# A change to a kernel

A Trainium2 kernel in Tile for eight cores. Each change is traced through the code before it is run; then its result is given, and at the end why.

## The inputs

From the reference program:

~~~python
kernel_name = 'mk_flamingo_gated_d1_seqx_r2_db0393'
~~~

The reference program's inputs, by name, type and shape, before any split over the cores:

~~~text
x: bfloat16 [16, 256, 512]
ctx_1024: bfloat16 [16, 256, 512]
g_xattn: bfloat16 [1]
g_ffn: bfloat16 [1]
L0_xattn_igate_w: bfloat16 [8, 1536]
L0_xattn_igate_b: bfloat16 [8]
L0_xattn_fgate_w: bfloat16 [8, 1536]
L0_xattn_fgate_b: bfloat16 [8]
L0_xattn_ln_scale: bfloat16 [512]
L0_ffn_router_w: bfloat16 [16, 512]
L0_ffn_expert_gate: bfloat16 [16, 512, 256]
L0_ffn_expert_up: bfloat16 [16, 512, 256]
L0_ffn_expert_down: bfloat16 [16, 256, 512]
L0_ffn_shared_gate: bfloat16 [512, 512]
L0_ffn_shared_up: bfloat16 [512, 512]
L0_ffn_shared_down: bfloat16 [512, 512]
~~~

## The kernel

This version passes the check below.

~~~python
from concourse import mybir
import concourse.bass as bass
from concourse.libnrt import PhysicalAddress, get_dma_mask_from_physical, logical_to_physical_core_id
F32 = mybir.dt.float32
F32R = mybir.dt.float32r
BF = mybir.dt.bfloat16
U32 = mybir.dt.uint32
ALU = mybir.AluOpType
ACTF = mybir.ActivationFunctionType
P = 128
D = 512
NH = 8
DH = 64
E = 16
CAP = 64
SL = E * CAP
def input_shard_spec():
    c = ("core_a", "core_b", "hbm")
    return {"x": (c, None, None), "ctx_1024": (c, None, None)}
def kernel(tc, ins, outs):
    nc = tc.nc
    V, S, G, T, SP = nc.vector, nc.scalar, nc.gpsimd, nc.tensor, nc.sync
    out = outs[0]
    ins = {k: v[tuple(slice(None) for _ in v.shape)] for k, v in ins.items()}
    from contextlib import ExitStack
    with ExitStack() as st:
        cp = st.enter_context(tc.sbuf_pool(name="const", bufs=1))
        wp = st.enter_context(tc.sbuf_pool(name="wts", bufs=1))
        pp = st.enter_context(tc.sbuf_pool(name="pers", bufs=1))
        k2 = st.enter_context(tc.sbuf_pool(name="work2", bufs=2))
        wr = st.enter_context(tc.sbuf_pool(name="wrot", bufs=5))
        t3 = st.enter_context(tc.sbuf_pool(name="t3", bufs=8))
        dmp = st.enter_context(tc.sbuf_pool(name="dmp", bufs=11))
        k3 = st.enter_context(tc.sbuf_pool(name="work3", bufs=4))
        k1 = st.enter_context(tc.sbuf_pool(name="work1", bufs=1))
        k4 = st.enter_context(tc.sbuf_pool(name="work4", bufs=4))
        psA = st.enter_context(tc.psum_pool(name="psA", bufs=6))
        psO = st.enter_context(tc.psum_pool(name="psO", bufs=1))
        blk = tc.block(schedule_with_timeline_sim=True)
        blk.__enter__()
        S.preload_act_table_set("natural_log_exp_and_others")
        def bank(dt=F32):
            n = 512 if dt != BF else 1024
            return psA.tile([P, n], dt, name="bk", tag="bk")
        xs = [pp.tile([P, 2, D], BF, name=f"x{b}") for b in range(2)]
        cs_ = [pp.tile([P, 2, D], BF, name=f"c{b}") for b in range(2)]
        graw = k4.tile([16, 3 * D], BF, name="graw", tag="graw", bufs=1)
        rraw = k4.tile([16, D], BF, name="rraw", tag="rraw", bufs=1)
        gbias = cp.tile([P, 16], BF, name="gbias")
        gg = cp.tile([P, 2], BF, name="gg")
        lnsc = k4.tile([P, D], BF, name="lnsc", tag="lnsc", bufs=1)
        def ldx(q, b, i):
            q.dma_start(out=xs[b][:, i, :], in_=ins["x"][b, i * P:(i + 1) * P, :])
        ldx(SP, 0, 0)
        S.dma_start(out=cs_[0][:], in_=ins["ctx_1024"][0].rearrange("(n p) d -> p n d", p=P))
        ldx(SP, 0, 1)
        S.dma_start(out=graw[0:8, :], in_=ins["L0_xattn_igate_w"])
        SP.dma_start(out=graw[8:16, :], in_=ins["L0_xattn_fgate_w"])
        SP.dma_start(out=xs[1][:], in_=ins["x"][1].rearrange("(n p) d -> p n d", p=P))
        SP.dma_start(out=cs_[1][:], in_=ins["ctx_1024"][1].rearrange("(n p) d -> p n d", p=P))
        SP.dma_start(out=gbias[:, 0:8], in_=ins["L0_xattn_igate_b"].unsqueeze(0).broadcast_to([P, 8]))
        SP.dma_start(out=gbias[:, 8:16], in_=ins["L0_xattn_fgate_b"].unsqueeze(0).broadcast_to([P, 8]))
        SP.dma_start(out=rraw[:], in_=ins["L0_ffn_router_w"])
        SP.dma_start(out=lnsc[:], in_=ins["L0_xattn_ln_scale"].unsqueeze(0).broadcast_to([P, D]))
        SP.dma_start(out=gg[:, 0:1], in_=ins["g_xattn"].unsqueeze(0).broadcast_to([P, 1]))
        SP.dma_start(out=gg[:, 1:2], in_=ins["g_ffn"].unsqueeze(0).broadcast_to([P, 1]))
        wsg = wp.tile([P, 4, D], BF, name="wsg")
        wsu = wp.tile([P, 4, D], BF, name="wsu")
        wsd = wp.tile([P, 4, D], BF, name="wsd")
        SP.dma_start(out=wsg[:], in_=ins["L0_ffn_shared_gate"].rearrange("(k p) i -> p k i", p=P))
        SP.dma_start(out=wsu[:], in_=ins["L0_ffn_shared_up"].rearrange("(k p) i -> p k i", p=P))
        def load_pair(pr):
            e = pr * 2
            tg = wr.tile([P, 2, 4, 256], BF, name="weg", tag="weg")
            tu = wr.tile([P, 2, 4, 256], BF, name="weu", tag="weu")
            td = wr.tile([P, 2, 2, D], BF, name="wed", tag="wed")
            SP.dma_start(out=tg[:], in_=ins["L0_ffn_expert_gate"][e:e + 2].rearrange("e (k p) i -> p e k i", p=P))
            SP.dma_start(out=tu[:], in_=ins["L0_ffn_expert_up"][e:e + 2].rearrange("e (k p) i -> p e k i", p=P))
            SP.dma_start(out=td[:], in_=ins["L0_ffn_expert_down"][e:e + 2].rearrange("e (k p) i -> p e k i", p=P))
            return tg, tu, td
        wpair = {pr: load_pair(pr) for pr in range(5)}
        SP.dma_start(out=wsd[:], in_=ins["L0_ffn_shared_down"].rearrange("(k p) i -> p k i", p=P))
        onesf = cp.tile([P, P], F32, name="onesf")
        V.memset(onesf[:], 1.0)
        idf = cp.tile([P, P], F32, name="idf")
        G.affine_select(out=idf[:], in_=onesf[:], pattern=[[1, P]], compare_op=ALU.is_equal, fill=0.0, base=0, channel_multiplier=-1)
        idb = cp.tile([P, P], BF, name="idb")
        V.tensor_copy(out=idb[:], in_=idf[:])
        mhalf = cp.tile([P, 2], F32, name="mhalf")
        V.memset(mhalf[:], -0.5)
        epsc = cp.tile([P, 2], F32, name="epsc")
        V.memset(epsc[:, 0:1], 1e-5)
        V.memset(epsc[:, 1:2], -2.0794415416798357)
        pm1 = cp.tile([P, NH, 2], F32, name="pm1")
        V.memset(pm1[:], -1.0)
        V.memset(pm1[:, :, 0:1], 1.0)
        onesb = cp.tile([P, P], BF, name="onesb")
        V.memset(onesb[:], 1.0)
        mneg = cp.tile([P, P], BF, name="mneg")
        V.memset(mneg[:], 0.0)
        zer = cp.tile([96, 256], F32, name="zer")
        V.memset(zer[:], 0.0)
        trif = cp.tile([P, P], F32, name="trif")
        G.affine_select(out=trif[:], in_=onesf[:], pattern=[[1, P]], compare_op=ALU.is_ge, fill=0.0, base=0, channel_multiplier=-1)
        sel8 = cp.tile([96, NH], F32, name="sel8")
        V.tensor_tensor(out=sel8[:], in0=idf[0:96, 0:8], in1=idf[0:96, 32:40], op=ALU.add)
        V.tensor_tensor(out=sel8[:], in0=sel8[:], in1=idf[0:96, 64:72], op=ALU.add)
        sel = cp.tile([96, NH, P], BF, name="sel")
        S.mul(out=sel[:], in_=sel8[:].unsqueeze(2).broadcast_to([96, NH, P]), mul=-1.0)
        aps = [pp.tile([P, 2, 3, 32], F32, name=f"ap{b}") for b in range(2)]
        for b in range(2):
            V.memset(aps[b][:], 0.0)
        G.affine_select(out=mneg[:], in_=mneg[:], pattern=[[1, P]], compare_op=ALU.is_ge, fill=-1e30, base=0, channel_multiplier=-1)
        trib = cp.tile([P, P], BF, name="trib")
        io16 = cp.tile([P, E], F32, name="io16")
        iot = cp.tile([P, CAP, E], BF, name="iot")
        wT = cp.tile([P, 12, 16], BF, name="wT")
        pw = bank(BF)
        for c in range(12):
            T.transpose(pw[:, c * 16:c * 16 + 16], graw[:, c * P:(c + 1) * P], idb[0:16, 0:16])
        V.tensor_scalar(out=wT[:, 0:4].rearrange("p a b -> p (a b)"), in0=pw[:, 0:64], scalar1=8.0, scalar2=None, op0=ALU.mult)
        V.tensor_copy(out=wT[:, 4:12].rearrange("p a b -> p (a b)"), in_=pw[:, 64:192])
        wrT = cp.tile([P, 4, 16], BF, name="wrT")
        tg2 = cp.tile([P, 2], F32, name="tg2")
        scx = cp.tile([P, D], F32, name="scx")
        def late_consts():
            G.affine_select(out=trib[:], in_=onesb[:], pattern=[[1, P]], compare_op=ALU.is_ge, fill=0.0, base=-1, channel_multiplier=-1)
            G.iota(iot[:], pattern=[[1, CAP], [0, E]], base=1, channel_multiplier=0, allow_small_or_imprecise_dtypes=True)
            G.iota(io16[:], pattern=[[1, E]], base=0, channel_multiplier=0, allow_small_or_imprecise_dtypes=True)
            pw = bank(BF)
            for c in range(4):
                T.transpose(pw[:, c * 16:c * 16 + 16], rraw[:, c * P:(c + 1) * P], idb[0:16, 0:16])
            V.tensor_copy(out=wrT[:].rearrange("p a b -> p (a b)"), in_=pw[:, 0:64])
            S.activation(out=tg2[:], in_=gg[:], func=ACTF.Exp, scale=2.0)
            V.tensor_scalar_add(out=tg2[:], in0=tg2[:], scalar1=1.0)
            V.reciprocal(out=tg2[:], in_=tg2[:])
            V.tensor_scalar(out=tg2[:], in0=tg2[:], scalar1=-2.0, scalar2=1.0, op0=ALU.mult, op1=ALU.add)
            V.tensor_scalar(out=scx[:], in0=lnsc[:], scalar1=tg2[:, 0:1], scalar2=None, op0=ALU.mult)
        def rstd2(mv, act, sixteen=False):
            rs = k4.tile([P, 2], F32, name="rs", tag="rs")
            if act:
                S.activation(out=rs[:], in_=mv[:, :, 1], func=ACTF.Ln, bias=epsc[:, 0:1])
                S.activation(out=rs[:], in_=rs[:], func=ACTF.Exp, scale=-0.5, bias=epsc[:, 1:2] if sixteen else 0.0)
            else:
                V.tensor_scalar(out=rs[:], in0=mv[:, :, 1], scalar1=1e-5, scalar2=None, op0=ALU.add)
                G.tensor_tensor(out=rs[:], in0=rs[:], in1=mhalf[:], op=ALU.pow)
            return rs
        def stats(srcs):
            mv = k4.tile([P, 2, 2], F32, name="mv", tag="mv")
            for i, s in enumerate(srcs):
                stt = k4.tile([P, 6], F32, name="bst", tag="bst")
                V.bn_stats(out=stt[:], in_=s)
                V.bn_aggr(out=mv[:, i, :], in_=stt[:])
            return mv
        st_ = [dict() for _ in range(2)]
        def stage1(b):
            d = st_[b]
            qh = t3.tile([P, 4, 256], BF, name="qh", tag="t3")
            ql = t3.tile([P, 4, 256], BF, name="ql", tag="t3")
            kT = t3.tile([P, 4, 256], BF, name="kT", tag="t3")
            va = pp.tile([P, 2, NH, 66], F32R, name=f"va{b}")
            gt = pp.tile([P, 2, 16], F32, name=f"gt{b}")
            d.update(qh=qh, ql=ql, kT=kT, va=va, gt=gt)
            mv = stats([xs[b][:, i, :] for i in range(2)])
            rs = rstd2(mv, True, True)
            for i in range(2):
                tsl = slice(i * P, (i + 1) * P)
                pk = bank(BF)
                for c in range(4):
                    T.transpose(pk[:, c * P:(c + 1) * P], cs_[b][:, i, c * P:(c + 1) * P], idb[:])
                S.copy(out=kT[:, :, tsl], in_=pk[:, 0:512].rearrange("p (c t) -> p c t", c=4))
            yield
            for i in range(2):
                tsl = slice(i * P, (i + 1) * P)
                q32 = k4.tile([P, D], F32, name="q32", tag="w512")
                V.tensor_scalar(out=q32[:], in0=xs[b][:, i, :], scalar1=mv[:, i, 0:1], scalar2=rs[:, i:i + 1], op0=ALU.subtract, op1=ALU.mult)
                pt = bank()
                for c in range(4):
                    T.transpose(pt[:, c * P:(c + 1) * P], q32[:, c * P:(c + 1) * P], idf[:])
                S.copy(out=qh[:, :, tsl], in_=pt[:].rearrange("p (c t) -> p c t", c=4))
                V.tensor_tensor(out=ql[:, :, tsl], in0=pt[:].rearrange("p (c t) -> p c t", c=4), in1=qh[:, :, tsl], op=ALU.subtract)
                yield
            pg = bank()
            for i in range(2):
                tsl = slice(i * P, (i + 1) * P)
                n = 0
                for (l, w0) in ((kT, 4), (kT, 8), (qh, 0), (ql, 0)):
                    for c in range(4):
                        T.matmul(pg[:, i * 16:i * 16 + 16], lhsT=l[:, c, tsl], rhs=wT[:, w0 + c, :], start=(n == 0), stop=(n == 15))
                        n += 1
            V.tensor_tensor(out=gt[:], in0=pg[:, 0:32].rearrange("p (i g) -> p i g", i=2), in1=gbias[:].unsqueeze(1).broadcast_to([P, 2, 16]), op=ALU.add)
            for i in range(2):
                G.tensor_copy(out=va[:, i, :, 0:64], in_=cs_[b][:, i, :].rearrange("p (h d) -> p h d", h=NH))
                G.tensor_copy(out=va[:, i, :, 64:66], in_=pm1[:])
            yield
        def stage2(b):
            d = st_[b]
            gt = d["gt"]
            f = gt[:, :, 8:16]
            ab = k2.tile([P, 2, 8], F32, name="ab", tag="ab")
            S.activation(out=ab[:], in_=f, func=ACTF.Abs)
            S.activation(out=ab[:], in_=ab[:], func=ACTF.Exp, scale=-1.0)
            S.activation(out=ab[:], in_=ab[:], func=ACTF.Ln, bias=1.0)
            lf = k2.tile([P, 2, 8], F32, name="lf", tag="lf")
            V.scalar_tensor_tensor(out=lf[:], in0=f, scalar=0.0, in1=ab[:], op0=ALU.min, op1=ALU.subtract)
            yield
            pc = bank()
            T.matmul(pc[:, 0:8], lhsT=trif[:], rhs=lf[:, 0, :], start=True, stop=True)
            T.matmul(pc[:, 8:16], lhsT=onesf[:], rhs=lf[:, 0, :], start=True, stop=False)
            T.matmul(pc[:, 8:16], lhsT=trif[:], rhs=lf[:, 1, :], start=False, stop=True)
            csb = k2.tile([P, 2, 8], F32, name="csb", tag="csb")
            ap = aps[b]
            for i in range(2):
                V.tensor_tensor(out=ap[:, i, :, 0:8], in0=gt[:, i, 0:8].unsqueeze(1).broadcast_to([P, 3, 8]),
                                in1=pc[:, i * 8:i * 8 + 8].unsqueeze(1).broadcast_to([P, 3, 8]), op=ALU.subtract)
            pa = bank()
            for i in range(2):
                T.transpose(pa[0:96, i * P:(i + 1) * P], ap[:, i].rearrange("p g h -> p (g h)"), idf[:])
            V.tensor_copy(out=csb[:], in_=pc[:, 0:16].rearrange("p (i h) -> p i h", i=2))
            yield
            M = k1.tile([96, 256], F32, name="M", tag="M")
            V.tensor_tensor_scan(out=M[:], data0=zer[:], data1=pa[0:96, 0:256], initial=-3e38, op0=ALU.add, op1=ALU.max)
            Ms = pp.tile([96, 256], BF, name=f"Ms{b}")
            r1 = k1.tile([96, 256], F32, name="r1", tag="r1")
            hb = k1.tile([96, 256], BF, name="hb", tag="hb")
            hb2 = k1.tile([96, 256], BF, name="hb2", tag="hb2")
            V.tensor_copy(out=hb[:], in_=M[:])
            S.copy(out=Ms[0:32], in_=M[0:32])
            V.tensor_tensor(out=r1[:], in0=M[:], in1=hb[:], op=ALU.subtract)
            S.copy(out=Ms[32:64], in_=r1[32:64])
            V.tensor_copy(out=hb2[64:96], in_=r1[64:96])
            V.tensor_tensor(out=Ms[64:96], in0=r1[64:96], in1=hb2[64:96], op=ALU.subtract)
            d.update(Ms=Ms, ap=ap, Dm=[None] * NH)
            yield
            pm = bank()
            for i in range(2):
                T.transpose(pm[:, i * 8:i * 8 + 8], M[0:8, i * P:(i + 1) * P], idf[0:8, 0:8])
            emx = pp.tile([P, 2, 8], F32, name=f"emx{b}")
            V.tensor_tensor(out=csb[:], in0=csb[:], in1=pm[:, 0:16].rearrange("p (i h) -> p i h", i=2), op=ALU.add)
            S.activation(out=emx[:], in_=csb[:], func=ACTF.Exp, scale=-1.0)
            V.tensor_scalar_add(out=emx[:], in0=emx[:], scalar1=1e-6)
            d.update(emx=emx)
            yield
        def dmat(b, h):
            d = st_[b]
            Ms, ap = d["Ms"], d["ap"]
            Dh = dmp.tile([P, 384], F32, name="Dm", tag="Dm")
            pb = bank()
            T.matmul(pb[:, 0:256], lhsT=sel[:, h, :], rhs=Ms[:, 0:256], start=True, stop=False)
            T.matmul(pb[:, 256:384], lhsT=sel[:, h, :], rhs=Ms[:, 128:256], start=False, stop=False)
            T.matmul(pb[:, 0:128], lhsT=idb[:], rhs=mneg[:], start=False, stop=False)
            T.matmul(pb[:, 256:384], lhsT=idb[:], rhs=mneg[:], start=False, stop=True)
            S.activation(out=Dh[:, 0:256], in_=pb[:, 0:256], func=ACTF.Exp, bias=ap[:, 0, 0, h:h + 1])
            S.activation(out=Dh[:, 256:384], in_=pb[:, 256:384], func=ACTF.Exp, bias=ap[:, 1, 0, h:h + 1])
            d["Dm"][h] = Dh
        def dmats(b):
            for h in range(NH):
                dmat(b, h)
                yield
        def stage3(b, early=False):
            d = st_[b]
            qh, ql, kT, va, emx = (d[k] for k in ("qh", "ql", "kT", "va", "emx"))
            hn = [k4.tile([P, NH, DH], F32, name="hn", tag="w512") for i in range(2)]
            bst = [k4.tile([P, 2, 6], F32, name="bsth", tag="bsth") for i in range(2)]
            for g in range(2):
                o = psO.tile([P, 2, 512], F32, name="po", tag="po")
                for pr in range(2):
                    hs = [g * 4 + pr * 2, g * 4 + pr * 2 + 1]
                    c = hs[0] // 2
                    sc = [bank(), bank()]
                    for (q, fl) in ((qh, 0), (ql, 1)):
                        for s, p0 in ((sc[0], 0), (sc[1], 64)):
                            ps = slice(p0, p0 + 64)
                            T.matmul(s[:, 0:256], lhsT=kT[ps, c, 0:128], rhs=q[ps, c, :], start=(fl == 0), stop=(fl == 1))
                    for (q, fl) in ((qh, 0), (ql, 1)):
                        for s, p0 in ((sc[0], 0), (sc[1], 64)):
                            ps = slice(p0, p0 + 64)
                            T.matmul(s[:, 256:384], lhsT=kT[ps, c, 128:256], rhs=q[ps, c, 128:256], start=(fl == 0), stop=(fl == 1))
                    if not early:
                        dmat(b, hs[0])
                        dmat(b, hs[1])
                    for j, h in enumerate(hs):
                        C = k3.tile([P, 384], F32R, name="C", tag="C")
                        V.tensor_tensor(out=C[:], in0=sc[j][:, 0:384], in1=d["Dm"][h][:], op=ALU.mult)
                        os = slice((h % 4) * 66, (h % 4) * 66 + 66)
                        T.matmul(o[:, 0, os], lhsT=C[:, 0:128], rhs=va[:, 0, h, :], start=True, stop=True)
                        T.matmul(o[:, 1, os], lhsT=C[:, 128:256], rhs=va[:, 0, h, :], start=True, stop=False)
                        T.matmul(o[:, 1, os], lhsT=C[:, 256:384], rhs=va[:, 1, h, :], start=False, stop=True)
                        yield
                ov = o[:, :, 0:264].rearrange("p i (h d) -> p i h d", h=4)
                den = k4.tile([P, 2, 4], F32, name="den", tag="den")
                V.scalar_tensor_tensor(out=den[:], in0=ov[:, :, :, 64], scalar=1e-6, in1=emx[:, :, g * 4:g * 4 + 4], op0=ALU.add, op1=ALU.max)
                V.scalar_tensor_tensor(out=den[:], in0=ov[:, :, :, 65], scalar=1e-6, in1=den[:], op0=ALU.add, op1=ALU.max)
                V.reciprocal(out=den[:], in_=den[:])
                for i in range(2):
                    V.tensor_tensor(out=hn[i][:, g * 4:g * 4 + 4, :], in0=ov[:, i, :, 0:64], in1=den[:, i].unsqueeze(2).broadcast_to([P, 4, 64]), op=ALU.mult)
                for i in range(2):
                    V.bn_stats(out=bst[i][:, g, :], in_=hn[i][:, g * 4:g * 4 + 4, :].rearrange("p h d -> p (h d)"))
                yield
            d["x1"] = [pp.tile([P, D], F32, name=f"x1{b}{i}") for i in range(2)]
            hf = [hn[i][:].rearrange("p h d -> p (h d)") for i in range(2)]
            mv = k4.tile([P, 2, 2], F32, name="mv", tag="mv")
            for i in range(2):
                V.bn_aggr(out=mv[:, i, :], in_=bst[i][:])
            rs = rstd2(mv, b == 0)
            for i in range(2):
                V.scalar_tensor_tensor(out=hf[i], in0=hf[i], scalar=mv[:, i, 0:1], in1=scx[:], op0=ALU.subtract, op1=ALU.mult)
            yield
            for i in range(2):
                V.scalar_tensor_tensor(out=d["x1"][i][:], in0=hf[i], scalar=rs[:, i:i + 1], in1=xs[b][:, i, :], op0=ALU.mult, op1=ALU.add)
            yield
        def stage4(b):
            d = st_[b]
            xh = t3.tile([P, 4, 256], BF, name="xh", tag="t3")
            xl = t3.tile([P, 4, 256], BF, name="xl", tag="t3")
            xnb = [pp.tile([P, D], BF, name=f"xnb{b}{i}") for i in range(2)]
            Pm = [k2.tile([P, CAP, E], BF, name="Pm", tag="Pm") for i in range(2)]
            Pw = [k2.tile([P, E, CAP], BF, name="Pw", tag="Pw") for i in range(2)]
            d.update(xh=xh, xnb=xnb, Pm=Pm, Pw=Pw)
            mv = stats([d["x1"][i][:] for i in range(2)])
            rs = rstd2(mv, b == 0)
            yield
            for i in range(2):
                tsl = slice(i * P, (i + 1) * P)
                xn = k4.tile([P, D], F32, name="xn", tag="w512")
                V.tensor_scalar(out=xn[:], in0=d["x1"][i][:], scalar1=mv[:, i, 0:1], scalar2=rs[:, i:i + 1], op0=ALU.subtract, op1=ALU.mult)
                G.tensor_copy(out=xnb[i][:], in_=xn[:])
                pt = bank()
                for c in range(4):
                    T.transpose(pt[:, c * P:(c + 1) * P], xn[:, c * P:(c + 1) * P], idf[:])
                S.copy(out=xh[:, :, tsl], in_=pt[:].rearrange("p (c t) -> p c t", c=4))
                V.tensor_tensor(out=xl[:, :, tsl], in0=pt[:].rearrange("p (c t) -> p c t", c=4), in1=xh[:, :, tsl], op=ALU.subtract)
                yield
            pl = bank()
            for i in range(2):
                tsl = slice(i * P, (i + 1) * P)
                n = 0
                for l in (xh, xl):
                    for c in range(4):
                        T.matmul(pl[:, i * 16:i * 16 + 16], lhsT=l[:, c, tsl], rhs=wrT[:, c, :], start=(n == 0), stop=(n == 7))
                        n += 1
            lg = k2.tile([P, 2, E], F32, name="lg", tag="lg")
            V.tensor_copy(out=lg[:], in_=pl[:, 0:32].rearrange("p (i e) -> p i e", i=2))
            mx = k2.tile([P, 2, 8], F32, name="mx", tag="mx")
            ix = k2.tile([P, 2, 8], U32, name="ix", tag="ix")
            for i in range(2):
                V.max_with_indices(out_max=mx[:, i], out_indices=ix[:, i], in_=lg[:, i])
            ixf = k2.tile([P, 2, 2], F32, name="ixf", tag="ixf")
            V.tensor_copy(out=ixf[:], in_=ix[:, :, 0:2])
            oh = k2.tile([P, 2, 2, E], BF, name="oh", tag="oh")
            V.tensor_tensor(out=oh[:].rearrange("p i k e -> p (i k) e"), in0=io16[:].unsqueeze(1).broadcast_to([P, 4, E]),
                            in1=ixf[:].rearrange("p i k -> p (i k)").unsqueeze(2).broadcast_to([P, 4, E]), op=ALU.is_equal)
            Mk = k2.tile([P, 2, E], BF, name="Mk", tag="Mk")
            V.tensor_tensor(out=Mk[:], in0=oh[:, :, 0], in1=oh[:, :, 1], op=ALU.add)
            pr = bank()
            T.matmul(pr[:, 0:16], lhsT=trib[:], rhs=Mk[:, 0, :], start=True, stop=True)
            T.matmul(pr[:, 16:32], lhsT=onesb[:], rhs=Mk[:, 0, :], start=True, stop=False)
            T.matmul(pr[:, 16:32], lhsT=trib[:], rhs=Mk[:, 1, :], start=False, stop=True)
            df = k2.tile([P, 2], F32, name="df", tag="df")
            V.tensor_tensor(out=df[:], in0=mx[:, :, 0], in1=mx[:, :, 1], op=ALU.subtract)
            S.activation(out=df[:], in_=df[:], func=ACTF.Tanh, scale=0.5)
            pos = k2.tile([P, 2, E], BF, name="pos", tag="pos")
            V.scalar_tensor_tensor(out=pos[:], in0=pr[:, 0:32].rearrange("p (i e) -> p i e", i=2), scalar=1.0, in1=Mk[:], op0=ALU.add, op1=ALU.mult)
            for i in range(2):
                V.tensor_tensor(out=Pm[i][:], in0=iot[:],
                                in1=pos[:, i].unsqueeze(1).broadcast_to([P, CAP, E]), op=ALU.is_equal)
            yield
            w1 = k2.tile([P, 2, 2], F32, name="w1", tag="w1")
            V.tensor_scalar(out=w1[:, :, 0], in0=df[:], scalar1=0.5, scalar2=0.5, op0=ALU.mult, op1=ALU.add)
            V.tensor_scalar(out=w1[:, :, 1], in0=df[:], scalar1=-0.5, scalar2=0.5, op0=ALU.mult, op1=ALU.add)
            wo = k2.tile([P, 2, 2, E], F32, name="wo", tag="wo")
            V.tensor_tensor(out=wo[:].rearrange("p i k e -> p (i k) e"), in0=oh[:].rearrange("p i k e -> p (i k) e"),
                            in1=w1[:].rearrange("p i k -> p (i k)").unsqueeze(2).broadcast_to([P, 4, E]), op=ALU.mult)
            wg = k2.tile([P, 2, E], BF, name="wg", tag="wg")
            V.tensor_tensor(out=wg[:], in0=wo[:, :, 0], in1=wo[:, :, 1], op=ALU.add)
            for i in range(2):
                G.tensor_tensor(out=Pw[i][:].rearrange("p e s -> p s e"), in0=Pm[i][:], in1=wg[:, i].unsqueeze(1).broadcast_to([P, CAP, E]), op=ALU.mult)
            yield
        def shared_up(b):
            d = st_[b]
            xh = d["xh"]
            ash = t3.tile([P, 4, 256], BF, name="ash", tag="t3")
            d["ash"] = ash
            for c0 in range(0, 4):
                gu = bank()
                for j, w in enumerate((wsg, wsu)):
                    for k in range(4):
                        T.matmul(gu[:, j * 256:(j + 1) * 256], lhsT=w[:, k, c0 * P:(c0 + 1) * P], rhs=xh[:, k, :], start=(k == 0), stop=(k == 3))
                sg = k4.tile([P, 256], BF, name="sg", tag="sg")
                S.activation(out=sg[:], in_=gu[:, 0:256], func=ACTF.Silu)
                V.tensor_tensor(out=ash[:, c0, :], in0=sg[:], in1=gu[:, 256:512], op=ALU.mult)
                yield
        def stage5(b, mine, order, evac):
            d = st_[b]
            xnb, Pm, Pw, ash = (d[k] for k in ("xnb", "Pm", "Pw", "ash"))
            xg = pp.tile([P, 4, SL], BF, name="xg", tag="xg")
            n = 0
            for s in range(2):
                for c in range(4):
                    pd = bank()
                    for i in range(2):
                        T.matmul(pd[:].rearrange("p (e s) -> p e s", e=8), lhsT=xnb[i][:, c * P:(c + 1) * P], rhs=Pm[i][:].rearrange("p s e -> p e s")[:, s * 8:(s + 1) * 8, :], start=(i == 0), stop=(i == 1))
                    evac(n)(out=xg[:, c, s * 512:(s + 1) * 512], in_=pd[:])
                    n += 1
                    yield
            Gt = pp.tile([P, 2, 8, P], BF, name="Gt", tag="Gt")
            y = pp.tile([P, 8, D], BF, name="y", tag="y")
            def gate_up(pr):
                tgw, tuw, tdw = wpair[pr]
                gu = bank()
                for j, w in enumerate((tgw, tuw)):
                    for e2 in range(2):
                        e = pr * 2 + e2
                        for c in range(2):
                            o0 = j * 256 + e2 * 128 + c * 64
                            for k in range(4):
                                T.matmul(gu[:, o0:o0 + 64], lhsT=w[:, e2, k, c * P:(c + 1) * P], rhs=xg[:, k, e * CAP:(e + 1) * CAP], start=(k == 0), stop=(k == 3))
                sg = k4.tile([P, 256], BF, name="sg", tag="sg")
                S.activation(out=sg[:], in_=gu[:, 0:256], func=ACTF.Silu)
                aT = k4.tile([P, 2, 2, 64], BF, name="aT", tag="aT")
                V.tensor_tensor(out=aT[:].rearrange("p a b c -> p (a b c)"), in0=sg[:], in1=gu[:, 256:512], op=ALU.mult)
                return aT
            def down(pr, aT, n):
                tdw = wpair[pr][2]
                py = bank()
                for c in range(2):
                    for e2 in range(2):
                        T.matmul(py[e2 * 64:(e2 + 1) * 64, :], lhsT=aT[:, e2, c, :], rhs=tdw[:, e2, c, :], start=(c == 0), stop=(c == 1))
                evac(n)(out=y[:, pr, :], in_=py[:])
            groups = [order[i:i + 2] for i in range(0, 8, 2)]
            prev = None
            for gi, gr in enumerate(groups):
                cur = []
                for pr in gr:
                    cur.append((pr, gate_up(pr)))
                    yield
                if gi == 1:
                    for i in range(2):
                        pg = bank(BF)
                        for c in range(8):
                            T.transpose(pg[:, c * P:(c + 1) * P], Pw[i][:].rearrange("p e s -> p (e s)")[:, c * P:(c + 1) * P], idb[:])
                        (S.copy if i else V.tensor_copy)(out=Gt[:, i].rearrange("p c t -> p (c t)"), in_=pg[:])
                        yield
                for n, (pr, aT) in enumerate(prev or []):
                    down(pr, aT, n)
                    yield
                prev = cur
            for n, (pr, aT) in enumerate(prev):
                down(pr, aT, n)
                yield
            for i in range(2):
                o = bank()
                for c in range(4):
                    T.matmul(o[:], lhsT=ash[:, c, i * P:(i + 1) * P], rhs=wsd[:, c, :], start=(c == 0), stop=False)
                for n, c in enumerate(order):
                    T.matmul(o[:], lhsT=Gt[:, i, c, :], rhs=y[:, c, :], start=False, stop=(n == 7))
                V.scalar_tensor_tensor(out=mine[:, i, :], in0=o[:], scalar=tg2[:, 1:2], in1=d["x1"][i][:], op0=ALU.mult, op1=ALU.add)
                yield
        def chain(*gs):
            for g in gs:
                yield from g
        def run(*gs):
            for g in gs:
                for _ in g:
                    pass
        def weave(a, na, b, nb):
            a, b = iter(a), iter(b)
            la = lb = True
            while la or lb:
                for _ in range(na):
                    if la:
                        la = next(a, a) is not a
                for _ in range(nb):
                    if lb:
                        lb = next(b, b) is not b
        mines = [pp.tile([P, 2, D], BF, name=f"mine{b}") for b in range(2)]
        alt = lambda n: (V.tensor_copy if n % 2 else S.copy)
        onA = lambda n: S.copy
        def lz(f, *a):
            yield from f(*a)
        def late():
            late_consts()
            yield
        run(stage1(0))
        weave(stage2(0), 1, lz(stage1, 1), 1)
        weave(stage3(0), 2, chain(late(), lz(stage2, 1)), 1)
        weave(stage4(0), 1, lz(dmats, 1), 2)
        def loads(prs):
            t = {}
            for pr in prs:
                e = pr * 2
                tg = wr.tile([P, 2, 4, 256], BF, name="weg", tag="weg")
                tu = wr.tile([P, 2, 4, 256], BF, name="weu", tag="weu")
                SP.dma_start(out=tg[:], in_=ins["L0_ffn_expert_gate"][e:e + 2].rearrange("e (k p) i -> p e k i", p=P))
                SP.dma_start(out=tu[:], in_=ins["L0_ffn_expert_up"][e:e + 2].rearrange("e (k p) i -> p e k i", p=P))
                t[pr] = (tg, tu)
            for pr in prs:
                e = pr * 2
                td = wr.tile([P, 2, 2, D], BF, name="wed", tag="wed")
                SP.dma_start(out=td[:], in_=ins["L0_ffn_expert_down"][e:e + 2].rearrange("e (k p) i -> p e k i", p=P))
                wpair[pr] = t[pr] + (td,)
        def weave2(a, b, counts):
            b = iter(b)
            for j, _ in enumerate(a):
                for _ in range(counts[j] if j < len(counts) else counts[-1]):
                    next(b, None)
            for _ in b:
                pass
        loads((5, 6, 7))
        weave2(chain(lz(stage3, 1, True), lz(stage4, 1)), chain(lz(shared_up, 0), lz(stage5, 0, mines[0], list(range(8)), onA)), [1] * 10 + [2, 3, 4, 3, 3, 4])
        loads((0, 1, 2))
        run(shared_up(1), stage5(1, mines[1], [3, 4, 5, 6, 7, 0, 1, 2], alt))
        blk.__exit__(None, None, None)
        ev = nc.dram_tensor("evbuf", [2, 8, P, 2 * D], BF, kind="Internal")
        phys = lambda l, nd: PhysicalAddress.from_phys(logical_to_physical_core_id(l, nd, trn_type="TRN2"))
        with tc.collective(replica_groups=[list(range(8))], shared_outs=[ev[b] for b in range(2)], sems=2) as cc:
            for b in range(2):
                mf = mines[b][:].rearrange("p n d -> p (n d)")
                for arm in tc.SwitchCoreId([mybir.EngineType.Pool, mybir.EngineType.SP], n=512):
                    rank = arm.logical % 8
                    base = arm.logical - rank
                    nd = arm.node_id_4
                    dst = logical_to_physical_core_id(base % 128, nd, trn_type="TRN2")
                    if rank:
                        pa = PhysicalAddress.from_phys(dst)
                        mask = get_dma_mask_from_physical(arm.pa.phys, dst)
                        cc.remote_dma(ev[b, rank], mf, remote_sem=cc.sems[b], pid=pa.pnc, routing_id=arm.pa.rid, dma_engine_mask=mask)
                    else:
                        cc.wait_entry_barrier(synchronizes=[ev[b]])
                        tot = 0
                        for r in range(1, 8):
                            src = logical_to_physical_core_id(base % 128 + r, nd, trn_type="TRN2")
                            tot += bin(get_dma_mask_from_physical(src, dst)).count("1")
                        cc.wait_inc(cc.sems[b], tot, acquire=[ev[b]])
                        SP.dma_start(out=out[b].rearrange("(n p) d -> p n d", p=P), in_=mines[b][:])
                        for r in range(1, 8):
                            SP.dma_start(out=out[2 * r + b].rearrange("(n p) d -> p n d", p=P), in_=ev[b, r].rearrange("p (n d) -> p n d", n=2))
~~~

## The check

Each version is built for the chip and then run in the instruction-level simulator with its race detector on. The run must end, and the outputs must be finite and agree with the reference within bounds. A version can fail by a data race, a semaphore race, a deadlock, NaN or inf, wrong values, a read of memory that it has not written, or a refusal by the build. The simulator fills memory that was never written with NaN and refuses most reads of bytes that still belong to an earlier tile. Tile gives a tile its slot at its first write; tiles of one tag take their slots in the order in which the code first writes them, while other ready work may be reordered; a deadlock over slots is found when the kernel is built.

## Change 1, to the kernel above

~~~diff
--- before.py
+++ after.py
@@ -153,6 +153,8 @@
                 V.bn_aggr(out=mv[:, i, :], in_=stt[:])
             return mv
         st_ = [dict() for _ in range(2)]
+        cmax = pp.tile([P, 2], F32, name="cmax")
+        cint = pp.tile([1, 1], mybir.dt.int32, name="cint")
         def stage1(b):
             d = st_[b]
             qh = t3.tile([P, 4, 256], BF, name="qh", tag="t3")
@@ -356,26 +358,81 @@
             T.matmul(pr[:, 0:16], lhsT=trib[:], rhs=Mk[:, 0, :], start=True, stop=True)
             T.matmul(pr[:, 16:32], lhsT=onesb[:], rhs=Mk[:, 0, :], start=True, stop=False)
             T.matmul(pr[:, 16:32], lhsT=trib[:], rhs=Mk[:, 1, :], start=False, stop=True)
+            T.matmul(pr[:, 32:48], lhsT=onesb[:], rhs=Mk[:, 0, :], start=True, stop=False)
+            T.matmul(pr[:, 32:48], lhsT=onesb[:], rhs=Mk[:, 1, :], start=False, stop=True)
             df = k2.tile([P, 2], F32, name="df", tag="df")
             V.tensor_tensor(out=df[:], in0=mx[:, :, 0], in1=mx[:, :, 1], op=ALU.subtract)
             S.activation(out=df[:], in_=df[:], func=ACTF.Tanh, scale=0.5)
-            pos = k2.tile([P, 2, E], BF, name="pos", tag="pos")
+            pos = pp.tile([P, 2, E], BF, name=f"pos{b}")
             V.scalar_tensor_tensor(out=pos[:], in0=pr[:, 0:32].rearrange("p (i e) -> p i e", i=2), scalar=1.0, in1=Mk[:], op0=ALU.add, op1=ALU.mult)
             for i in range(2):
                 V.tensor_tensor(out=Pm[i][:], in0=iot[:],
                                 in1=pos[:, i].unsqueeze(1).broadcast_to([P, CAP, E]), op=ALU.is_equal)
             yield
+            V.reduce_max(out=cmax[:, b:b + 1], in_=pr[:, 32:48], axis=mybir.AxisListType.X)
             w1 = k2.tile([P, 2, 2], F32, name="w1", tag="w1")
             V.tensor_scalar(out=w1[:, :, 0], in0=df[:], scalar1=0.5, scalar2=0.5, op0=ALU.mult, op1=ALU.add)
             V.tensor_scalar(out=w1[:, :, 1], in0=df[:], scalar1=-0.5, scalar2=0.5, op0=ALU.mult, op1=ALU.add)
             wo = k2.tile([P, 2, 2, E], F32, name="wo", tag="wo")
             V.tensor_tensor(out=wo[:].rearrange("p i k e -> p (i k) e"), in0=oh[:].rearrange("p i k e -> p (i k) e"),
                             in1=w1[:].rearrange("p i k -> p (i k)").unsqueeze(2).broadcast_to([P, 4, E]), op=ALU.mult)
-            wg = k2.tile([P, 2, E], BF, name="wg", tag="wg")
+            wg = pp.tile([P, 2, E], BF, name=f"wg{b}")
+            d.update(pos=pos, wg=wg)
             V.tensor_tensor(out=wg[:], in0=wo[:, :, 0], in1=wo[:, :, 1], op=ALU.add)
             for i in range(2):
                 G.tensor_tensor(out=Pw[i][:].rearrange("p e s -> p s e"), in0=Pm[i][:], in1=wg[:, i].unsqueeze(1).broadcast_to([P, CAP, E]), op=ALU.mult)
             yield
+        def extra_round(b):
+            d = st_[b]
+            xnb, pos, wg = d["xnb"], d["pos"], d["wg"]
+            Pm = [k2.tile([P, CAP, E], BF, name="Pm", tag="Pm") for i in range(2)]
+            Pw = [k2.tile([P, E, CAP], BF, name="Pw", tag="Pw") for i in range(2)]
+            V.tensor_scalar(out=pos[:], in0=pos[:], scalar1=float(-CAP), scalar2=None, op0=ALU.add)
+            for i in range(2):
+                V.tensor_tensor(out=Pm[i][:], in0=iot[:], in1=pos[:, i].unsqueeze(1).broadcast_to([P, CAP, E]), op=ALU.is_equal)
+                V.tensor_tensor(out=Pw[i][:].rearrange("p e s -> p s e"), in0=Pm[i][:], in1=wg[:, i].unsqueeze(1).broadcast_to([P, CAP, E]), op=ALU.mult)
+            xg = pp.tile([P, 4, SL], BF, name="xg", tag="xg")
+            Gt = pp.tile([P, 2, 8, P], BF, name="Gt", tag="Gt")
+            y = pp.tile([P, 8, D], BF, name="y", tag="y")
+            for s in range(2):
+                for c in range(4):
+                    pd = bank()
+                    for i in range(2):
+                        T.matmul(pd[:].rearrange("p (e s) -> p e s", e=8), lhsT=xnb[i][:, c * P:(c + 1) * P], rhs=Pm[i][:].rearrange("p s e -> p e s")[:, s * 8:(s + 1) * 8, :], start=(i == 0), stop=(i == 1))
+                    V.tensor_copy(out=xg[:, c, s * 512:(s + 1) * 512], in_=pd[:])
+            for i in range(2):
+                pg = bank(BF)
+                for c in range(8):
+                    T.transpose(pg[:, c * P:(c + 1) * P], Pw[i][:].rearrange("p e s -> p (e s)")[:, c * P:(c + 1) * P], idb[:])
+                V.tensor_copy(out=Gt[:, i].rearrange("p c t -> p (c t)"), in_=pg[:])
+            for e in range(E):
+                tg = t3.tile([P, 4, 256], BF, name="xtg", tag="t3")
+                tu = t3.tile([P, 4, 256], BF, name="xtu", tag="t3")
+                td = t3.tile([P, 2, D], BF, name="xtd", tag="t3")
+                SP.dma_start(out=tg[:], in_=ins["L0_ffn_expert_gate"][e].rearrange("(k p) i -> p k i", p=P))
+                SP.dma_start(out=tu[:], in_=ins["L0_ffn_expert_up"][e].rearrange("(k p) i -> p k i", p=P))
+                SP.dma_start(out=td[:], in_=ins["L0_ffn_expert_down"][e].rearrange("(k p) i -> p k i", p=P))
+                gu = bank()
+                for j, w in enumerate((tg, tu)):
+                    for c in range(2):
+                        o0 = j * 128 + c * 64
+                        for k in range(4):
+                            T.matmul(gu[:, o0:o0 + 64], lhsT=w[:, k, c * P:(c + 1) * P], rhs=xg[:, k, e * CAP:(e + 1) * CAP], start=(k == 0), stop=(k == 3))
+                sg = k4.tile([P, 256], BF, name="sg", tag="sg")
+                S.activation(out=sg[:, 0:128], in_=gu[:, 0:128], func=ACTF.Silu)
+                aT = k4.tile([P, 2, 2, 64], BF, name="aT", tag="aT")
+                V.tensor_tensor(out=aT[:, 0].rearrange("p b c -> p (b c)"), in0=sg[:, 0:128], in1=gu[:, 128:256], op=ALU.mult)
+                py = bank()
+                q = slice((e % 2) * 64, (e % 2) * 64 + 64)
+                for c in range(2):
+                    T.matmul(py[q, :], lhsT=aT[:, 0, c, :], rhs=td[:, c, :], start=(c == 0), stop=(c == 1))
+                V.tensor_copy(out=y[q, e // 2, :], in_=py[q, :])
+            for i in range(2):
+                o = bank()
+                for c in range(8):
+                    T.matmul(o[:], lhsT=Gt[:, i, c, :], rhs=y[:, c, :], start=(c == 0), stop=(c == 7))
+                acc = mines[0][:, i, :] if b == 0 else d["x1"][i][:]
+                V.scalar_tensor_tensor(out=acc, in0=o[:], scalar=tg2[:, 1:2], in1=acc, op0=ALU.mult, op1=ALU.add)
         def shared_up(b):
             d = st_[b]
             xh = d["xh"]
@@ -508,6 +565,15 @@
                 pass
         loads((5, 6, 7))
         weave2(chain(lz(stage3, 1, True), lz(stage4, 1)), chain(lz(shared_up, 0), lz(stage5, 0, mines[0], list(range(8)), onA)), [1] * 10 + [2, 3, 4, 3, 3, 4])
+        V.tensor_tensor(out=cint[:], in0=cmax[0:1, 0:1], in1=cmax[0:1, 1:2], op=ALU.max)
+        blk.__exit__(None, None, None)
+        cnt = nc.values_load(cint[0:1, 0:1], min_val=0, max_val=256)
+        with tc.If(cnt > CAP):
+            with tc.For_i(0, 3, 1):
+                for b in range(2):
+                    extra_round(b)
+        blk = tc.block(schedule_with_timeline_sim=True)
+        blk.__enter__()
         loads((0, 1, 2))
         run(shared_up(1), stage5(1, mines[1], [3, 4, 5, 6, 7, 0, 1, 2], alt))
         blk.__exit__(None, None, None)
~~~

### Trace

1. The diff, hunk by hunk.
 - Hunk 1: `cmax` [P, 2] F32 and `cint` [1, 1] int32, both in `pp`.
 - Hunk 2, in `stage4`: two more matmuls into `pr[:, 32:48]`. `pos` and `wg` move from `k2` to `pp` under per-batch names. A `reduce_max` of `pr[:, 32:48]` follows the yield.
 - Hunk 2, new `extra_round(b)`: new tiles under tags `Pm` and `Pw` (`k2`, bufs=2), `xg`, `Gt`, `y` (`pp`, bufs=1), `t3` (8), `sg`, `aT` (4) and `bk` (6). It updates `pos` in place and accumulates into `mines[0]` or `x1` of batch 1.
 - Hunk 3: `cint` is computed, the block is closed, `values_load`, `If(cnt > CAP)`, `For_i(0, 3, 1)` around both rounds, then a new block for the rest.

2. Count matmuls. The group on columns 32:48 opens with `start=True` and closes with `stop=True`. The groups on 0:16 and 16:32 have already had their last matmul issued, in TensorE program order. The Trainium skill (PSUM page) says a first matmul clears the written-bits of the bank, not its data; closed groups need no further accumulation. The next matmul on 32:48 adds where the first set bits. Columns 32:48 hold, on every partition, the count of each expert over 256 tokens.

3. `V.reduce_max(out=cmax[:, b:b + 1], in_=pr[:, 32:48], ...)` runs after a yield, when the woven generator may have asked for more banks. `pr` stays live until this read, because the release depends on all accessors. The read needs only TensorE work already issued, so it holds one of six banks a little longer. VectorE may read fp32 from PSUM, and the output is in SBUF. Nothing wrong here.

4. Space. Per partition, in bytes with small tiles rounded to 32: const 10560, wts 12288, pers 56768, work2 10176, wrot 61440, t3 16384, dmp 16896, work3 6144, work1 3072, work4 18176. The sum is 211904. The usable limit is about 212,800. Moving `pos` and `wg` is neutral (2 × 64 bytes each in both places); `cmax` and `cint` add 64. That leaves about 900 bytes by this count. PSUM is 6 + 2 = 8 banks, unchanged.

5. The value that drives the `If`. `cmax[:, 0:1]` is written in `stage4(0)` and `cmax[:, 1:2]` in `stage4(1)`; `weave2` drains both before `V.tensor_tensor(out=cint[:], ...)`. All operands start at partition 0, in SBUF. A count is an integer of at most 256, so conversion to int32 is exact, and the declared bounds 0 to 256 hold.

6. Arithmetic of the rounds. A selected token has `pos` 1..256, an unselected one 0; integers this small are exact in bf16. The first trip subtracts 64, so 65..128 match `iot` values 1..64; the second takes 129..192, the last 193..256. Unselected tokens are at -64, -128, -192 and never match. For batch 0 the sum goes onto `mines[0]`, already written by `stage5(0)`. For batch 1 it goes onto `x1`, which `stage5(1)` adds later. Values are sound if the code can run.

7. Slots for `t3` in the rounds. `xh` of batch 1 is still needed by `shared_up(1)`, after the loop. Other earlier `t3` tiles have had their last reads: `qh`, `ql`, `kT` of both batches, `xh`/`xl` of batch 0, `xl` of batch 1, `ash` of batch 0. Seven of eight slots can be free, and each expert takes three. With slots taken from a free pool this moves.

8. Slots for `xg`, `Gt`, `y`, one each. The `stage5(0)` tiles have finished all reads before the `If`. Those of `stage5(1)` are first written after it. Batch 0's round frees them for batch 1's within a trip. No live tile is in the way.

9. Slots for `Pm`, bufs=2. In code order the first writes are:
 - tiles 1 and 2: `stage4(0)`, last read by `stage5(0)`;
 - tiles 3 and 4: `stage4(1)`, stored by `d.update(xh=xh, xnb=xnb, Pm=Pm, Pw=Pw)`;
 - tiles 5 and 6: `extra_round(0)`;
 - tiles 7 and 8: `extra_round(1)`.
 
 Before the `If`, tiles 1 and 2 are free and tiles 3 and 4 occupy both slots. Does tile 3 have a later reader? `run(shared_up(1), stage5(1, mines[1], ...))` follows the loop, and `stage5` opens with `xnb, Pm, Pw, ash = (d[k] for k in ("xnb", "Pm", "Pw", "ash"))`. `extra_round` binds `Pm` locally and never updates `d`, so these are tiles 3 and 4, read by the dispatch matmul `rhs=Pm[i][:].rearrange(...)`.

10. Following that. Tile 5's first write is `V.tensor_tensor(out=Pm[i][:], in0=iot[:], ...)` inside `For_i`. It needs a slot; both belong to tiles 3 and 4. Their release depends on the `stage5(1)` matmuls, which are in the block after the `If`. The body of the `If` is scheduled as one unit and cannot be interleaved with outside instructions, and those matmuls first write `bk` tiles, which take their slots in code order behind the body's own `bk` tiles, so those matmuls cannot move ahead. The write waits for the release, and the release waits for code behind the write. The cycle does not depend on runtime counts: the body is scheduled whether or not the branch would be taken.

11. `Pw` has the same shape: bufs=2, batch 1's two tiles filled by `G.tensor_tensor(out=Pw[i]...)` in `stage4(1)` and read by the transposes `Pw[i][:].rearrange("p e s -> p (e s)")` in `stage5(1)`. Its new pair in `extra_round` has no slot either.

12. Remaining place: `loads((0, 1, 2))` moves behind the loop and into the new block. Its `weg`, `weu`, `wed` slots come from pairs 3, 4 and 5; pairs 3 to 7 stay for batch 1, five live pairs while 0, 1, 2 wait for 3, 4, 5 to be read. The order `[3, 4, 5, 6, 7, 0, 1, 2]` reads 3, 4 and 5 first, and `extra_round` does not touch these tags.

13. Weighing. The `Pm` slot cycle is certain on every schedule and is met first, when slots are assigned at build; `Pw` repeats it. A lesser possibility is a builder refusal over the new control flow, on which the printed lines show nothing. The forecast is a deadlock over slots, found by the build.

Verdict before the run: it deadlocks (chance of passing: 4 in 100).

### Result

The version deadlocked.

~~~text
concourse.bass_interp.DeadlockException: Deadlock detected!
Tile Pm_1564 (needed by I-1551, BassTileConditionalBlock from kernel.py::571) is waiting for a slot of tag 'Pm' (without tag= or offset=, a tile's tag is its name) of pool 'work2' (bufs=2); all of that tag's slots are held by Pm_1167, Pm_1168.
If the tiles on a line above must be live at the same time, raise bufs= for their tag or give some of them another tag.
Core 0, ins I-2724, BassTileConditionalBlock from kernel.py::579 deadlocked waiting for instruction I-2713, InstTensorScalarPtr from kernel.py::435 to complete in instruction I-2724
Core 0, ins I-2724, BassTileConditionalBlock from kernel.py::579 deadlocked waiting for instruction I-2723, InstTensorScalarPtr from kernel.py::435 to complete in instruction I-2724
Core 0, ins I-2724, BassTileConditionalBlock from kernel.py::579 deadlocked waiting for instruction I-2678, InstDMACopy from kernel.py::414 to start in instruction I-2724
Core 0, ins I-2724, BassTileConditionalBlock from kernel.py::579 deadlocked waiting for instruction I-2697, InstActivation from kernel.py::422 to start in instruction I-2724
Core 0, ins I-2724, BassTileConditionalBlock from kernel.py::579 deadlocked waiting for instruction I-2159, InstTensorCopy from kernel.py::402 to start in instruction I-2724
Core 0, ins I-2724, BassTileConditionalBlock from kernel.py::579 deadlocked waiting for instruction I-2197, InstTensorCopy from kernel.py::407 to start in instruction I-2724
Core 0, ins I-2724, BassTileConditionalBlock from kernel.py::579 deadlocked waiting for instruction I-2238, InstTensorCopy from kernel.py::429 to start in instruction I-2724
Core 0, ins I-2724, BassTileConditionalBlock from kernel.py::579 deadlocked waiting for instruction I-2699, InstTensorTensor from kernel.py::424 to start in instruction I-2724
[cut]
~~~

## Trying a fix

Steps 9 to 11 found this fault. Pm_1564 is the first `Pm` tile of `extra_round(0)`; Pm_1167 and Pm_1168 are batch 1's pair, kept for `stage5(1)`; bufs=2. The message is cut. Both tags' new pairs move to `t3`, whose slots are equally large; the about 900 spare bytes fit no more.

~~~diff
--- before.py
+++ after.py
@@ -386,6 +386,6 @@
             d = st_[b]
             xnb, pos, wg = d["xnb"], d["pos"], d["wg"]
-            Pm = [k2.tile([P, CAP, E], BF, name="Pm", tag="Pm") for i in range(2)]
-            Pw = [k2.tile([P, E, CAP], BF, name="Pw", tag="Pw") for i in range(2)]
+            Pm = [t3.tile([P, CAP, E], BF, name="xPm", tag="t3") for i in range(2)]
+            Pw = [t3.tile([P, E, CAP], BF, name="xPw", tag="t3") for i in range(2)]
             V.tensor_scalar(out=pos[:], in0=pos[:], scalar1=float(-CAP), scalar2=None, op0=ALU.add)
             for i in range(2):
~~~

A `t3` slot holds 2048 bytes, exactly one `Pm` or `Pw` tile. Batch 1's `xh` keeps one of eight; four matrices and three expert weights take the other seven, so no wait closes a cycle. Batch 1's originals stay intact for `stage5(1)`. No bytes are added. The remaining risk is a fault hidden behind the deadlock, in `values_load`, the nested loop or the space total; that weighs less than the clean slot count. Chance of passing: 77 in 100.

The patched version deadlocked.

~~~text
concourse.bass_interp.DeadlockException: Deadlock detected!
Tile xPm_1564 (needed by I-1551, BassTileConditionalBlock from kernel.py::571) is waiting for a slot of tag 't3' of pool 't3' (bufs=8); only 1 of that tag's slots is held (by xh_1163), but this control-flow block can't start until as many are free as its body uses.
If the tiles on a line above must be live at the same time, raise bufs= for their tag or give some of them another tag.
Core 0, ins I-2724, BassTileConditionalBlock from kernel.py::579 deadlocked waiting for instruction I-2713, InstTensorScalarPtr from kernel.py::435 to complete in instruction I-2724
Core 0, ins I-2724, BassTileConditionalBlock from kernel.py::579 deadlocked waiting for instruction I-2723, InstTensorScalarPtr from kernel.py::435 to complete in instruction I-2724
[cut]
~~~

### A second try, on top of the first

The first cause was right but its patch fell short. `Pm_1564` became `xPm_1564` and now waits for `t3`. The conditional block of line 571 needs, at its start, as many free slots as its body uses; `xh_1163`, batch 1's `xh` for `shared_up(1)`, holds one of eight, so only seven are free. The body writes far more than eight `t3` tiles: likely it uses all eight. `shared_up(1)` stands behind the `If`, and its matmuls first write `bk` tiles, which follow the body's own in code order, so `xh_1163` cannot be released first. The change's own expert weights would likely meet this too. The rest of the message is cut. A repair must leave no tile of the body's tags live across the `If`. Moving it behind `stage5(1)` does that for `Pm`, `Pw` and `t3` without space; batch 1's sum then goes onto `mines[1]`, and the `k2` tags return.

~~~diff
--- before.py
+++ after.py
@@ -386,6 +386,6 @@
             d = st_[b]
             xnb, pos, wg = d["xnb"], d["pos"], d["wg"]
-            Pm = [t3.tile([P, CAP, E], BF, name="xPm", tag="t3") for i in range(2)]
-            Pw = [t3.tile([P, E, CAP], BF, name="xPw", tag="t3") for i in range(2)]
+            Pm = [k2.tile([P, CAP, E], BF, name="Pm", tag="Pm") for i in range(2)]
+            Pw = [k2.tile([P, E, CAP], BF, name="Pw", tag="Pw") for i in range(2)]
             V.tensor_scalar(out=pos[:], in0=pos[:], scalar1=float(-CAP), scalar2=None, op0=ALU.add)
             for i in range(2):
@@ -432,5 +432,5 @@
                 for c in range(8):
                     T.matmul(o[:], lhsT=Gt[:, i, c, :], rhs=y[:, c, :], start=(c == 0), stop=(c == 7))
-                acc = mines[0][:, i, :] if b == 0 else d["x1"][i][:]
+                acc = mines[b][:, i, :]
                 V.scalar_tensor_tensor(out=acc, in0=o[:], scalar=tg2[:, 1:2], in1=acc, op0=ALU.mult, op1=ALU.add)
         def shared_up(b):
@@ -567,4 +567,6 @@
         weave2(chain(lz(stage3, 1, True), lz(stage4, 1)), chain(lz(shared_up, 0), lz(stage5, 0, mines[0], list(range(8)), onA)), [1] * 10 + [2, 3, 4, 3, 3, 4])
         V.tensor_tensor(out=cint[:], in0=cmax[0:1, 0:1], in1=cmax[0:1, 1:2], op=ALU.max)
+        loads((0, 1, 2))
+        run(shared_up(1), stage5(1, mines[1], [3, 4, 5, 6, 7, 0, 1, 2], alt))
         blk.__exit__(None, None, None)
         cnt = nc.values_load(cint[0:1, 0:1], min_val=0, max_val=256)
@@ -573,9 +575,4 @@
                 for b in range(2):
                     extra_round(b)
-        blk = tc.block(schedule_with_timeline_sim=True)
-        blk.__enter__()
-        loads((0, 1, 2))
-        run(shared_up(1), stage5(1, mines[1], [3, 4, 5, 6, 7, 0, 1, 2], alt))
-        blk.__exit__(None, None, None)
         ev = nc.dram_tensor("evbuf", [2, 8, P, 2 * D], BF, kind="Internal")
         phys = lambda l, nd: PhysicalAddress.from_phys(logical_to_physical_core_id(l, nd, trn_type="TRN2"))
~~~

Behind `stage5(1)` every earlier tile of `Pm`, `Pw`, `t3`, `xg`, `Gt`, `y`, `sg`, `aT` and `bk` has had its last reader, so the body finds all slots free. What stays live, such as `pos`, `wg`, `xnb` and `mines`, has names of its own. Space is unchanged. Both batches add onto written `mines`, in bf16, before the collective reads them. A fault in the control flow itself may still be hidden, but the slot cycle is closed. Chance of passing: 83 in 100.

The patched version passed the check.

The run confirms that the build now orders the kernel and that its outputs pass; it was not run on a chip, and no line shows whether the `If` was taken. The patch cures the fault. It gives up the rounds' place between the batches, the second block and fp32 sums for batch 1. "must leave no tile of the body's tags live" is too strong: enough free slots suffice. The body's use of all eight `t3` slots was guessed.

## Why change 1 failed

An `If` is scheduled as one unit whatever `cnt` is, so a slot that its body needs cannot come from a release that has to stay behind it, as that of batch 1's `Pm` tiles has to here. The passing run moves the unit behind `stage5(1)`. Before the change no conditional stood between batch 1's writers and last readers.

The first patch uncovered a second rule, stated in its message: the block starts only when as many slots of a tag are free as its body uses. Reuse inside the body does not lower that to the tiles live at one moment, so seven free `t3` slots did not do, though at most seven body tiles had to be live together.

On a chip. The build stops while the instructions are being ordered, so no program exists and nothing reaches a chip.

The trace in hindsight. The forecast was right. Steps 9 and 10 decided it. Step 5 has a false phrase: it says that `weave2` drains both `stage4(0)` and `stage4(1)`; `stage4(0)` is drained earlier, by `weave(stage4(0), 1, lz(dmats, 1), 2)`, and the order that step needs still holds. Step 7 counts seven free `t3` slots rightly, but its conclusion, "With slots taken from a free pool this moves", counts three tiles at a time, and the first try's run shows that the whole body's use has to be free at its start. Step 12 is not settled: the messages name a `BassTileConditionalBlock` at line 579, the end of the second block, whose `loads((0, 1, 2))` needs slots held by pairs 3 to 7, which that same block reads. No printed line reports a fault there, and the passing patch removes that block. Step 11's shape for `Pw` was never reported alone; the patched version removes it together with that of `Pm`. The passing run settles the doubt over a refusal of the control flow, since the patched version keeps the `If`, `For_i` and `values_load`.

To carry over. When a conditional or loop body is inserted between a tile's writer and its last reader, count for every tag the slots that the whole body uses, and compare them with the tag's slots minus those held by earlier tiles that only code which has to stay behind the body still reads; reuse inside the body does not lower the count.
